# A change to a kernel

A Trainium2 kernel in raw Bass. Each change is traced through the code before it is run; then its result is given, and at the end why.

## The inputs

The reference program's inputs, by name, type and shape:

~~~text
L0_attn_u: float32 [8, 512, 128]
L0_attn_dt: float32 [64]
L0_attn_A: float32 [64]
L0_attn_Bmat: float32 [128, 64]
L0_attn_C: float32 [64, 128]
L0_attn_D: float32 [128]
L0_attn_norm_w: float32 [128]
L0_ffn_w_red: float32 [128, 16]
L0_ffn_wg: float32 [8, 16]
L0_ffn_W1: float32 [8, 128, 256]
L0_ffn_b1: float32 [8, 256]
L0_ffn_W2: float32 [8, 256, 128]
L0_ffn_b2: float32 [8, 128]
L0_c: float32 [8, 128]
L0_wmod: float32 [128, 768]
L1_attn_Wq: float32 [1024, 128]
L1_attn_Wk: float32 [1024, 128]
L1_attn_Wv: float32 [1024, 128]
L1_attn_Wlr: float32 [32, 128]
L1_attn_Wbeta: float32 [32, 128]
L1_attn_Wo: float32 [128, 1024]
L1_attn_W_in_init: float32 [1, 64, 16, 64]
L1_attn_W_out_init: float32 [1, 64, 16, 64]
L1_ffn_Wg: float32 [128, 8]
L1_ffn_W1: float32 [8, 128, 512]
L1_ffn_b1: float32 [8, 512]
L1_ffn_W2: float32 [8, 512, 128]
L1_ffn_b2: float32 [8, 128]
L1_c: float32 [8, 128]
L1_wmod: float32 [128, 768]
~~~

## The kernel

This version passes the check below. Parts that the changes do not touch are left out, as marked.

~~~python
from contextlib import ExitStack
import concourse.bass as bass
from concourse import mybir
ALU = mybir.AluOpType
ACT = mybir.ActivationFunctionType
AX_X = mybir.AxisListType.X
F32 = mybir.dt.float32
BF16 = mybir.dt.bfloat16
I32 = mybir.dt.int32
ds = bass.ds
P = 128
B, L, C = 8, 512, 128
BP = B // 2
CH = 64
NC = L // CH
T = BP * NC
W8 = NC * C
S = 64
E = 8
F0 = 256
F1 = 512
CAP = 256
H, D = 16, 64
HP = H // 2
HD = H * D
TILES0 = T + E
GRP = 4
ACT_TILES = 5
LN_ONCE = (0, 1, 2, 6)
LN_EPS, RMS_EPS = 1e-5, 1e-6
BASE_LR, BASE_WD = 0.001, 0.9
SA, CA, GA, SB, CB, GB = range(6)
class Chain:
    def __init__(self, eng, sem):
        self.eng, self.sem, self.base, self.k = eng, sem, 0, 0
    def link(self, ins):
        ins.then_inc(self.sem, 1)
        self.k += 1
        self.eng.wait_ge(self.sem, self.base + self.k)
    def enter(self, i, per):
        self.outer, self.per = self.base + self.k, per
        self.base, self.k = self.outer + i * per, 0
    def step(self):
        assert self.k == self.per, (self.k, self.per)
        self.base, self.k = self.outer, 0
    def leave(self, n):
        if self.k:
            self.step()
        self.base = self.outer + n * self.per
def program(nc, A):
    ctx = ExitStack()
    with ctx:
        def sb(name, shape, dt=F32):
            return ctx.enter_context(nc.sbuf_tensor(name, shape, dt))
        def sem(name):
            return ctx.enter_context(nc.semaphore(name))
        x_sb = sb("x_sb", [P, T * C])
        mod = [sb(f"mod{l}", [P, BP * 6 * C]) for l in range(2)]
        ident = sb("ident", [P, P])
        ones_f = sb("ones_f", [P, P])
        hT = sb("hT", [P, (T + 1) * P])
        w_qkv = sb("w_qkv", [P, 3 * HD])
        w_o = sb("w_o", [P, HP * C])
        small = sb("small", [P, 512])
        masks = sb("masks", [P, 4 * P], BF16)
        before, before_own, all_ones, own_ones = (masks[:, n * P:(n + 1) * P] for n in range(4))
        iota_b = sb("iota_b", [P, CAP], BF16)
        consts = sb("consts", [P, 128])
        iota_t, first_w, edges, tile_no = (consts[:, a:b] for a, b in ((0, 40), (40, 48), (56, 88), (88, 120)))
        part_no, batch_bit = consts[:, 120:121], consts[:, 121:122]
        arena = sb("arena", [P, 31744])
        def view(at, n, dt=F32):
            v = arena[:, at:at + n]
            return v if dt is F32 else v.bitcast(dt)
        sums, var, rstd = small[:, 0:T], small[:, 32:32 + T], small[:, 64:64 + T]
        ln_eps, rms_eps = small[:, 96:97], small[:, 97:98]
        dt2, a2, dts, decay = (small[:, 98 + n:99 + n] for n in range(4))
        dt_terms = small[:, 102:106]
        psum = ctx.enter_context(nc.psum_tensor("psum", [P, 4096], F32))
        ps = [psum[:, 1024 * i:1024 * (i + 1)] for i in (0, 2, 1, 3)]
        xc = view(0, T * C)
        sq = view(4096, T * C)
        stats = view(8192, 6 * T)
        spread = view(8384, 3 * T)
        yg = [view(8704 + 1024 * u, W8) for u in range(2)]
        states = [view(12800 + L * u, L) for u in range(2)]
        xs = [view(10752 + 1024 * u, W8) for u in range(2)]
        a_bc = view(15872, L)
        nb = view(16384, S)
        bmat = view(16448, S)
        normw = view(16512, 1)
        cmat = view(16576, C)
        d_row = view(13824, 4 * C)
        ct = view(17000, 16)
        cth = view(17016, 16)
        st = [view(17100 + 512 * l, 512) for l in range(2)]
        wm = [view(18200 + 768 * l, 768) for l in range(2)]
        w1a, w2a, b1a, b2a = view(12288, E * F0), view(14336, E * F0), view(16384, E * F0), view(18432, E * C)
        logits, shifted, e_exp, pick, onehot, cum, rank = (view(19456 + 256 * n, T * E) for n in range(7))
        onehot_b = view(21504, T * E // 2, BF16)
        n_cmp = view(21632, 320)
        tile_hot = view(21952, T * 40)
        w_gate, wg_n, wg_s, wg_t, wred_t = view(23232, E), view(23240, 16), view(23256, 16), view(23272, E), view(23280, C)
        r_hot = view(0, T * P // 2, BF16)
        t_rhs = view(2048, T * 80 // 2, BF16)
        gx = [view(4096 + 512 * u, GRP * C) for u in range(2)]
        xg = view(5120, GRP * C)
        hb = view(5632, GRP * F0)
        hgT = view(6656, GRP * F0)
        o_st = [view(7680 + 512 * u, GRP * C) for u in range(2)]
        back = [view(21504 + 1024 * u, W8) for u in range(2)]
        route = sb("route", [P, 1024])
        mx, m2, slot_f, tile_f, row_f, score, e_sum, n_tiles, t_end, t_start = (route[:, 32 * n:32 * n + 32] for n in range(10))
        wk, pos, e_of, keep = (route[:, 320 + 64 * n:384 + 64 * n] for n in range(4))
        id_f = route[:, 576:656]
        ids_i = route[:, 656:696].bitcast(I32)
        t_exp_i = route[:, 696:736].bitcast(I32)
        slot_i = route[:, 736:800].bitcast(I32)
        tile_i = route[:, 800:832].bitcast(I32)
        t_exp_f = route[:, 864:904]
        w1s = [view(12288 + 512 * u, F1) for u in range(2)]
        w2s = view(19840, E * F1)
        b1t, b2b = view(14336, E * 4), view(14400, E * C)
        wg1 = view(15424, E)
        lg1, sh1, pr1 = view(15488, 256), view(15744, 256), view(16000, 256)
        oh1 = view(16256, 512)
        ohb1 = view(16768, 256, BF16)
        run1 = view(17024, 512)
        rk1, scr1 = view(17536, 512), view(18048, 512)
        own_t, both_t, off1 = view(18560, 64), view(18624, 64), view(18688, 64)
        rhs1 = view(18752, 1024, BF16)
        numbers = view(17024, 512, BF16)
        cnt1 = view(19776, 16)
        pos_hot = view(0, T * P, BF16)
        gx1 = [view(4096 + 256 * u, 2 * C) for u in range(2)]
        xg1 = view(5120, 2 * C)
        hg1 = [view(5632 + 1024 * u, 4 * 2 * C) for u in range(2)]
        back1 = view(0, 2 * BP * W8)
        o1_st = [view(7680 + 256 * u, 2 * C) for u in range(2)]
        h_dram = [nc.dram_tensor(f"h_rows{f}", (B * L, C), F32, kind="Internal").ap() for f in range(2)]
        o_dram = nc.dram_tensor("o_rows", (TILES0 * P, C), F32, kind="Internal").ap()
        y_dram = nc.dram_tensor("y_rows", (P + 2 * B * L, C), F32, kind="Internal").ap()
        w_lb = view(14336, S)
        own_f, parity = view(12288, P), view(12416, P)
        tg = [view(16384 + 512 * u, 512) for u in range(2)]
        t_tok = view(17408, T * 2 * H)
        rate_sums = view(18432, 64)
        rate_diag = view(18496, 1024)
        rate_row, rate_pair, rate_half = small[:, 432:464], small[:, 464:480], small[:, 480:496]
        qk = [view(2048 * u, 2048) for u in range(2)]
        th = [view(4096 + 1024 * u, 1024) for u in range(2)]
        vT = [view(6144 + 1024 * u, 1024) for u in range(2)]
        v_tok = [view(8192 + 1024 * u, 1024) for u in range(2)]
        p_tok, k_tok, g_tok = view(10240, 1024), view(11264, 1024), view(12288, 1024)
        oT, w_outT = view(13312, 1024), view(14336, 1024)
        zs_at, eye_at = 15360, 23488
        zs = [view(zs_at + 2048 * u, 2048) for u in range(2)]
        wd, lr = view(19456, 1024), view(20480, 1024)
        eye = view(eye_at, D)
        w_in = [view(23552 + 2048 * bp, 1024) for bp in range(BP)]
        w_out = [view(24576 + 2048 * bp, 1024) for bp in range(BP)]
        y_gated = small[:, 128:256]
        z_max = small[:, 256:288]
        z_sum, z_rec = ([small[:, 288 + 64 * k + 32 * u:320 + 64 * k + 32 * u] for u in range(2)] for k in range(2))
        s_sum = small[:, 416:432]
        phase_end, passed = sem("phase_end"), sem("passed")
        x_in, c_in, wm_in, a0_in = sem("x_in"), sem("c_in"), sem("wm_in"), sem("a0_in")
        stats_done, difference_made = sem("stats_done"), sem("difference_made")
        consts_made, dve_step, pool_step = sem("consts_made"), sem("dve_step"), sem("pool_step")
        cond_tanh, cond_spread = sem("cond_tanh"), sem("cond_spread")
        mod_mm, mod_out = sem("mod_mm"), sem("mod_out")
        ln_var, ln_std, ln_rates, ln_normed, ln_scaled = (sem("ln_" + n) for n in ("var", "std", "rates", "normed", "scaled"))
        h_ready, h_turned, hT_ready = (sem(n) for n in ("h_ready", "h_turned", "hT_ready"))
        a0_exp, a0_par, a0_sq, a0_sum, a0_rms, a0_rec, a0_normed, a0_up, a0_scan, a0_spread, a0_y, a0_gated, a0_added = (
            sem("a0_" + n) for n in ("exp", "par", "sq", "sum", "rms", "rec", "normed", "up", "scan", "spread", "y", "gated", "added"))
        a1_w, wlb_in = sem("a1_w"), sem("wlb_in")
        rt_mm, rt_tanh, rt_sum, rt_spread, rt_wd, rt_lr, rt_tok, rt_tok_tanh = (
            sem("rt_" + n) for n in ("mm", "tanh", "sum", "spread", "wd", "lr", "tok", "tok_tanh"))
        pe_z, pe_a, pe_vt, pe_kt, pe_pv, pe_pq, pe_pk, pe_pt, pe_ow, pe_gout, pe_y, pe_gin = (
            sem("pe_" + n) for n in ("z", "a", "vt", "kt", "pv", "pq", "pk", "pt", "ow", "gout", "y", "gin"))
        w_set, eye_set = sem("w_set"), sem("eye_set")
        z_maxed, z_added, pa_done, s_done, am_done = (sem(n) for n in ("z_maxed", "z_added", "pa_done", "s_done", "am_done"))
        z_centered, z_summed, pk_norm, pq_norm, silu_q, silu_k, g_done, wout_new, y_scaled, win_new = (
            sem(n) for n in ("z_centered", "z_summed", "pk_norm", "pq_norm", "silu_q", "silu_k", "g_done", "wout_new", "y_scaled", "win_new"))
        z_exp, vT_out, tanh_q, tanh_k, vtok_out, ktok_out, ptok_out, oT_out, woutT_out = (
            sem(n) for n in ("z_exp", "vT_out", "tanh_q", "tanh_k", "vtok_out", "ktok_out", "ptok_out", "oT_out", "woutT_out"))
        v_scaled, k_scaled, wout_dec, win_dec, x_added = (sem(n) for n in ("v_scaled", "k_scaled", "wout_dec", "win_dec", "x_added"))
        h_stored = sem("h_stored")
        lg_mm, lg_out, ex_done, oh_done, cnt_done, rhs_ready, ids_mm, gw = (
            sem(n) for n in ("lg_mm", "lg_out", "ex_done", "oh_done", "cnt_done", "rhs_ready", "ids_mm", "gw"))
        f0_w, f1_b = sem("f0_w"), sem("f1_b")
        f1_w = [sem(f"f1_w{u}") for u in range(2)]
        y_zeroed, y_scattered, o1_free, y_sum, y_second, x_final = (
            sem(n) for n in ("y_zeroed", "y_scattered", "o1_free", "y_sum", "y_second", "x_final"))
        y_in = [sem(f"y_in{bp}") for bp in range(BP)]
        gathered = [sem(f"gathered{u}") for u in range(2)]
        x_turned, xg_ready, h_mm, hb_ready, hg_ready, hg_turned, hgT_ready, o_mm, o_ready = (
            sem("ex_" + n) for n in ("x_turned", "xg_ready", "h_mm", "hb_ready", "hg_ready", "hg_turned", "hgT_ready", "o_mm", "o_ready"))
        o_stored = [sem(f"o_stored{u}") for u in range(2)]
        back_in = [sem(f"back_in{u}") for u in range(2)]
        back_used, hot_made = sem("back_used"), sem("hot_made")
        out_sem = sem("out_sem")
        block = ctx.enter_context(nc.Block())
        def tiles(ap, i, n=NC):
            return ap[:, ds(i * (n * C), n * C)].rearrange("p (t c) -> p t c", c=C)
        def mod_of(l, bp, j):
            return mod[l][:, ds(bp * (6 * C) + j * C, C)]
        def over_tiles(ap, n=NC):
            return ap.unsqueeze(1).to_broadcast([P, n, C])
        def finish(eng, n):
            eng.drain().then_inc(phase_end, 1)
            eng.wait_ge(phase_end, 5 * n)
        def after(eng, sem, n):
            if n > 0:
                eng.wait_ge(sem, n)
        def tile_of(t):
            return t % BP * NC + t // BP
        def slot(r, j):
            return 4 * (j // 2) + 2 * r + j % 2
        def apart(eng):
            eng.sem_inc(passed, 1)
        def experts_of(eng, g):
            four = eng.value_load(t_exp_i[0:1, ds(g, 1)], min_val=0, max_val=E ** GRP - 1)
            return [((four >> (3 * t)) & (E - 1)).with_bounds(min_val=0, max_val=E - 1) for t in range(GRP)]
        @block.sync
        def _(sp):
            for b in range(B):
                bp, be = divmod(b, 2)
                sp.dma_start(x_sb[be * CH:(be + 1) * CH, bp * W8:(bp + 1) * W8].rearrange("p (t c) -> p t c", c=C),
                             A["L0_attn_u"][b].rearrange("(t p) c -> p t c", p=CH)).then_inc(x_in, 16)
            for l in range(2):
                sp.dma_start(ct[:, 8 * l:8 * l + 8], A[f"L{l}_cT"]).then_inc(c_in, 16)
                sp.dma_start(wm[l], A[f"L{l}_wmod"]).then_inc(wm_in, 16)
            col = lambda v: v.rearrange("(a b) -> a b", b=1)
            row = lambda v: v.rearrange("(a b) -> a b", a=1)
            for be in range(2):
                half = slice(be * S, be * S + S)
                sp.dma_start(dt2[half], col(A["L0_attn_dt"])).then_inc(a0_in, 16)
                sp.dma_start(a2[half], col(A["L0_attn_A"])).then_inc(a0_in, 16)
                sp.dma_start(cmat[half], A["L0_attn_C"]).then_inc(a0_in, 16)
            sp.dma_start(bmat, A["L0_attn_Bmat"]).then_inc(a0_in, 16)
            sp.dma_start(normw, col(A["L0_attn_norm_w"])).then_inc(a0_in, 16)
            sp.dma_start(d_row[0:1, :].rearrange("a (k c) -> a k c", c=C),
                         row(A["L0_attn_D"]).unsqueeze(1).to_broadcast([1, 4, C])).then_inc(a0_in, 16)
            sp.dma_start(wg_s[0:E, :], A["L0_ffn_wg"]).then_inc(gw, 16)
            sp.dma_start(wred_t[0:16, :], A["L0_ffn_w_redT"]).then_inc(gw, 16)
            for n, w in enumerate(("Wq", "Wk", "Wv")):
                sp.dma_start(w_qkv[:, n * HD:(n + 1) * HD], A[f"L1_attn_{w}T"]).then_inc(a1_w, 16)
            wo4 = A["L1_attn_WoT"].rearrange("(j e r d) c -> e r d j c", e=2, r=2, d=D)
            for q in range(2):
                for r in range(2):
                    sp.dma_start(w_o[r * D:(r + 1) * D, q * 512:(q + 1) * 512].rearrange("d (j c) -> d j c", c=C),
                                 wo4[q ^ r, r]).then_inc(a1_w, 16)
            finish(sp, 1)
            for bp in range(BP):
                for be in range(2):
                    half = slice(be * 512, be * 512 + 512)
                    for r in range(2):
                        sp.dma_start(w_in[bp][r * D:(r + 1) * D, half].rearrange("d (p c) -> d p c", c=D),
                                     A["W_inT"].rearrange("(p r) d c -> r d p c", r=2)[r]).then_inc(w_set, 16)
                        for g in range(2):
                            for q in range(2):
                                sp.dma_start(w_out[bp][q * D:(q + 1) * D, half].rearrange("d (g r j c) -> d g r j c", g=2, r=2, c=D)[:, g, r],
                                             A["W_out"].rearrange("(g j e r) d c -> g e r d j c", g=2, e=2, r=2)[g, q ^ r, r]
                                             ).then_inc(w_set, 16)
            finish(sp, 2)
            def store_h(f, k):
                with sp.Fori(0, BP) as bp:
                    sp.wait_ge(h_ready, bp + (4 * k + 1))
                    sp.dma_start(h_dram[f][ds(bp * (NC * P), NC * P), :].rearrange("(t p) c -> p t c", p=P),
                                 tiles(xc, bp)).then_inc(h_stored, 16)
            sp.dma_start(w1a.rearrange("c (e f) -> c e f", e=E), A["L0_ffn_W1"].rearrange("e c f -> c e f")).then_inc(f0_w, 16)
            sp.dma_start(w2a.rearrange("r (e j c) -> r e j c", e=E, j=2),
                         A["L0_ffn_W2"].rearrange("e (j r) c -> r e j c", r=P)).then_inc(f0_w, 16)
            sp.dma_start(b1a, A["L0_ffn_b1"].rearrange("(a e) f -> a (e f)", a=1).to_broadcast([P, E * F0])).then_inc(f0_w, 16)
            sp.dma_start(b2a, A["L0_ffn_b2"].rearrange("(a e) f -> a (e f)", a=1).to_broadcast([P, E * C])).then_inc(f0_w, 16)
            store_h(0, 1)
            finish(sp, 3)
            finish(sp, 4)
            with sp.Fori(0, TILES0 // GRP // 2) as i:
                for u in range(2):
                    g = i * 2 + u
                    sp.wait_ge(o_ready, g * GRP + GRP)
                    sp.dma_start(o_dram[ds(g * (GRP * P), GRP * P), :].rearrange("(t p) c -> p t c", p=P),
                                 o_st[u].rearrange("p (t c) -> p t c", c=C)).then_inc(o_stored[u], 16)
            for u in range(2):
                sp.wait_ge(o_stored[u], 16 * (TILES0 // GRP // 2) + 16)
            finish(sp, 5)
            sp.dma_start(w_lb[:, 0:32], A["L1_attn_WlrT"]).then_inc(wlb_in, 16)
            sp.dma_start(w_lb[:, 32:64], A["L1_attn_WbetaT"]).then_inc(wlb_in, 16)
            finish(sp, 6)
            for n in range(2 * BP):
                r0 = P + n * NC * P
                sp.dma_start(y_dram[r0:r0 + NC * P, :].rearrange("(t p) c -> p t c", p=P),
                             hT[:, T * P:(T + 1) * P].unsqueeze(1).to_broadcast([P, NC, C])).then_inc(y_zeroed, 16)
            finish(sp, 7)
            sp.dma_start(wg1, A["L1_ffn_Wg"]).then_inc(gw, 16)
            sp.dma_start(b1t, A["L1_b1_cols"]).then_inc(f1_b, 16)
            sp.dma_start(b2b, A["L1_ffn_b2"].rearrange("(a e) f -> a (e f)", a=1).to_broadcast([P, E * C])).then_inc(f1_b, 16)
            def expert_weights(e, u):
                sp.dma_start(w1s[u], A["L1_ffn_W1"].rearrange("e c f -> (e c) f")[ds(e * C, C), :]).then_inc(f1_w[u], 16)
            for u in range(2):
                expert_weights(u, u)
            store_h(1, 3)
            sp.dma_start(w2s.rearrange("r (e j c) -> r e j c", e=E, j=4),
                         A["L1_ffn_W2"].rearrange("e (j r) c -> r e j c", r=P)).then_inc(f1_b, 16)
            finish(sp, 8)
            with sp.Fori(1, E // 2) as i:
                for u in range(2):
                    e = i * 2 + u
                    sp.wait_ge(h_mm, e + (TILES0 - 1))
                    expert_weights(e, u)
            finish(sp, 9)
            for bp in range(BP):
                for k in range(2):
                    r0 = P + k * B * L + bp * NC * P
                    sp.dma_start(back1[:, (2 * bp + k) * W8:(2 * bp + k + 1) * W8].rearrange("p (t c) -> p t c", c=C),
                                 y_dram[r0:r0 + NC * P, :].rearrange("(t p) c -> p t c", p=P)).then_inc(y_in[bp], 16)
            for b in range(B):
                bp, be = divmod(b, 2)
                sp.wait_ge(x_final, bp + 1)
                sp.dma_start(A["out"][b].rearrange("(t p) c -> p t c", p=CH),
                             x_sb[be * CH:(be + 1) * CH, bp * W8:(bp + 1) * W8].rearrange("p (t c) -> p t c", c=C)
                             ).then_inc(out_sem, 16)
            finish(sp, 10)
            sp.wait_ge(out_sem, 16 * B)
        @block.gpsimd
        def _(pool):
            chain = Chain(pool, pool_step)
            chain.link(pool.memset(ident[:, :], 0.0))
            chain.link(pool.memset(ones_f[:, :], 1.0))
            chain.link(pool.memset(ln_eps, LN_EPS))
            chain.link(pool.memset(rms_eps, RMS_EPS))
            chain.link(pool.memset(hT[:, T * P:(T + 1) * P], 0.0))
            chain.link(pool.affine_select(out=ident[:, :], in_=ident[:, :], compare_op=ALU.not_equal, fill=1.0, base=0,
                               pattern=[[-1, P]], channel_multiplier=1))
            chain.link(pool.memset(masks[:, :], 1.0))
            chain.link(pool.memset(part_no, 0.0))
            chain.link(pool.affine_select(out=masks[:, 0:2 * P].rearrange("q (k p) -> q k p", k=2), in_=masks[:, 0:2 * P].rearrange("q (k p) -> q k p", k=2),
                               compare_op=ALU.is_gt, fill=0.0, base=0, pattern=[[0, 2], [1, P]], channel_multiplier=-1))
            chain.link(pool.memset(before_own[0:CH, CH:P], 0.0))
            chain.link(pool.memset(own_ones[0:CH, CH:P], 0.0))
            chain.link(pool.memset(own_ones[CH:P, 0:CH], 0.0))
            imprecise = dict(allow_small_or_imprecise_dtypes=True)
            chain.link(pool.iota(iota_b[:, :], pattern=[[1, CAP]], base=0, channel_multiplier=0, **imprecise))
            chain.link(pool.iota(iota_t, pattern=[[1, 40]], base=0, channel_multiplier=0, **imprecise))
            chain.link(pool.iota(first_w, pattern=[[-1, E]], base=E, channel_multiplier=0, **imprecise))
            chain.link(pool.iota(edges, pattern=[[P, T]], base=0, channel_multiplier=0, **imprecise))
            chain.link(pool.iota(tile_no, pattern=[[1, T]], base=0, channel_multiplier=0, **imprecise))
            chain.link(pool.iota(part_no, pattern=[[0, 1]], base=0, channel_multiplier=1, **imprecise))
            chain.link(pool.memset(rate_row, 0.0))
            chain.link(pool.affine_select(out=rate_row[0:32, :], in_=rate_row[0:32, :], compare_op=ALU.not_equal, fill=1.0, base=0,
                                          pattern=[[-1, 2 * H]], channel_multiplier=1))
            chain.link(pool.memset(batch_bit[0:CH], 0.0))
            chain.link(pool.memset(batch_bit[CH:P], 1.0))
            pool.sem_inc(consts_made, 1)
            for u in range(2):
                chain.link(pool.memset(xs[u], 0.0))
                pool.sem_inc(o_stored[u], 16)
            finish(pool, 1)
            def add_shift(l, k, j):
                with pool.Fori(0, BP) as bp:
                    pool.wait_ge(ln_scaled, bp + (4 * min(k, 2) + 1))
                    pool.tensor_tensor(tiles(xc, bp), tiles(xc, bp), over_tiles(mod_of(l, bp, j)), ALU.add).then_inc(h_ready, 1)
            add_shift(0, 0, SA)
            with pool.Fori(0, 2) as i:
                for u in range(2):
                    bp = i * 2 + u
                    pool.wait_ge(a0_gated, bp + 1)
                    pool.tensor_tensor(tiles(x_sb, bp), tiles(x_sb, bp), yg[u].rearrange("p (t c) -> p t c", c=C), ALU.add
                                       ).then_inc(a0_added, 1)
            finish(pool, 2)
            def rows_of(table, n):
                return bass.IndirectOffsetOnAxis(ap=table[:, n:n + 1], axis=0)
            def gather_back():
                for bp in range(BP):
                    u = bp % 2
                    pool.wait_ge(back_used, bp + 1)
                    apart(pool)
                    for t in range(NC):
                        pool.indirect_dma_start(back[u][:, t * C:(t + 1) * C], None, o_dram[:, :], rows_of(slot_i, bp * NC + t),
                                                bounds_check=TILES0 * P - 1, oob_is_err=False).then_inc(back_in[u], 16)
            add_shift(0, 1, SB)
            finish(pool, 3)
            finish(pool, 4)
            pool.wait_ge(h_stored, 64)
            for g in range(TILES0 // GRP):
                u = g % 2
                pool.wait_ge(x_turned, g + 1)
                apart(pool)
                for t in range(GRP):
                    pool.indirect_dma_start(gx[u][:, t * C:(t + 1) * C], None, h_dram[0][:, :], rows_of(ids_i, g * GRP + t),
                                            bounds_check=B * L - 1, oob_is_err=False).then_inc(gathered[u], 16)
            finish(pool, 5)
            gather_back()
            finish(pool, 6)
            pool.tensor_copy(eye[0:D, :], ident[0:D, 0:D])
            pool.tensor_copy(eye[D:P, :], ident[D:P, D:P]).then_inc(eye_set, 1)
            pool.wait_ge(w_set, 16 * 80)
            def decay(w, k, t, done):
                w4 = w[t % BP].rearrange("r (b p c) -> r b p c", b=2, c=D)
                d4 = wd[:, tile_of(t) * 32:tile_of(t) * 32 + 32].rearrange("r (b k p) -> r k b p", b=2, k=2)[:, k]
                pool.tensor_tensor(w4, w4, d4.unsqueeze(3).to_broadcast([P, 2, HP, D]), ALU.mult).then_inc(done, 1)
            def decay_out(t):
                pool.wait_ge(pe_ow, t + 1)
                after(pool, wout_new, t - 3)
                decay(w_out, 1, t, wout_dec)
            def decay_in(t):
                pool.wait_ge(pe_z, 2 * t + 2)
                after(pool, win_new, t - 3)
                decay(w_in, 0, t, win_dec)
            def rate(x, k, t, done):
                x3 = x.rearrange("r (h d) -> r h d", d=D)
                pool.tensor_tensor(x3, x3, lr[:, tile_of(t) * 32 + k * H:tile_of(t) * 32 + k * H + H].unsqueeze(2).to_broadcast([P, H, D]),
                                   ALU.mult).then_inc(done, 1)
            def scale_v(t):
                pool.wait_ge(vtok_out, t + 1)
                rate(v_tok[t % 2], 1, t, v_scaled)
            def scale_k(t):
                pool.wait_ge(ktok_out, t + 1)
                rate(k_tok, 0, t, k_scaled)
            def normalise_p(t, k, done):
                pool.wait_ge(z_summed, t + 1)
                z4 = zs[t % 2].rearrange("r (s k b n) -> r s k b n", s=8, k=2, b=2)[:, :, k]
                r3 = z_rec[t % 2].rearrange("r (s k b) -> r s k b", s=8, k=2)[:, :, k]
                pool.tensor_tensor(z4, z4, r3.unsqueeze(3).to_broadcast([P, 8, 2, CH]), ALU.mult).then_inc(done, 1)
            def make_g(t):
                pool.wait_ge(am_done, t + 1)
                pool.tensor_tensor(g_tok, g_tok, p_tok, ALU.mult).then_inc(g_done, 1)
            def add_y(t):
                pool.wait_ge(y_scaled, t + 1)
                x = x_sb[:, tile_of(t) * C:(tile_of(t) + 1) * C]
                pool.tensor_tensor(x, x, y_gated, ALU.add).then_inc(x_added, 1)
            for i in range(-1, T + 1):
                if 0 <= i - 1 < T:
                    add_y(i - 1)
                if 0 <= i < T:
                    decay_out(i)
                if 0 <= i < T:
                    scale_k(i)
                if 0 <= i + 1 < T:
                    normalise_p(i + 1, 0, pq_norm)
                if 0 <= i < T:
                    decay_in(i)
                if 0 <= i < T:
                    make_g(i)
                if 0 <= i + 1 < T:
                    normalise_p(i + 1, 1, pk_norm)
                if 0 <= i + 1 < T:
                    scale_v(i + 1)
            finish(pool, 7)
            add_shift(1, 3, SB)
            finish(pool, 8)
            pool.wait_ge(h_stored, 128)
            def fetch_rows(e):
                pool.wait_ge(x_turned, e + (TILES0 // GRP + 1))
                apart(pool)
                for t in range(2):
                    pool.indirect_dma_start(gx1[e % 2][:, t * C:(t + 1) * C], None, h_dram[1][:, :], rows_of(ids_i, e + E * t),
                                            bounds_check=B * L - 1, oob_is_err=False).then_inc(gathered[e % 2], 16)
            def scatter_rows(e, t):
                after(pool, y_scattered, e * 32 + t * 16)
                apart(pool)
                pool.indirect_dma_start(y_dram[:, :], rows_of(ids_i, e + (2 * E + E * t)), o1_st[e % 2][:, t * C:(t + 1) * C], None,
                                        bounds_check=P + 2 * B * L - 1, oob_is_err=False).then_inc(y_scattered, 16)
            for e in range(3):
                fetch_rows(e)
            pool.sem_inc(o1_free, 2)
            pool.wait_ge(y_zeroed, 32 * BP)
            for e in range(E):
                pool.wait_ge(o_ready, e + (TILES0 + 1))
                scatter_rows(e, 0)
                if e:
                    pool.sem_inc(o1_free, 1)
                if e + 3 < E:
                    fetch_rows(e + 3)
                scatter_rows(e, 1)
            pool.wait_ge(y_scattered, 32 * E)
            finish(pool, 9)
            with pool.Fori(0, BP) as bp:
                pool.wait_ge(y_sum, bp + 1)
                pool.tensor_tensor(tiles(x_sb, bp), tiles(x_sb, bp), tiles(back1, bp * 2), ALU.add).then_inc(x_final, 1)
            finish(pool, 10)
        @block.scalar
        def _(act):
            act.wait_ge(c_in, 32)
            act.activation(cth, ct, ACT.Tanh, scale=0.5).then_inc(cond_tanh, 1)
            def modulations_out(l):
                for bp in range(BP):
                    n = BP * l + bp
                    act.wait_ge(mod_mm, n + 1)
                    act.activation(mod[l][:, bp * 6 * C:(bp + 1) * 6 * C], ps[n % 4][:, 0:6 * C],
                                   ACT.Copy).then_inc(mod_out, 1)
            modulations_out(0)
            act.wait_ge(a0_in, 16 * 9)
            act.activation(dt_terms[:, 0:1], dt2, ACT.Exp, scale=-1.0).then_inc(a0_exp, 1)
            act.wait_ge(a0_par, 1)
            act.activation(decay, dt_terms[:, 3:4], ACT.Exp, scale=-1.0).then_inc(a0_exp, 1)
            modulations_out(1)
            finish(act, 1)
            def normalise(k):
                act.wait_ge(ln_var, LN_ONCE[k] + 1)
                act.activation(rstd, var, ACT.Sqrt, bias=ln_eps, scale=1.0 / C).then_inc(ln_std, 1)
                act.wait_ge(ln_rates, LN_ONCE[k] + 1)
                with act.Fori(0, BP) as bp:
                    for t in range(ACT_TILES):
                        last = act.activation(xc[:, ds(bp * W8 + t * C, C)], x_sb[:, ds(bp * W8 + t * C, C)], ACT.Identity,
                                              scale=rstd[:, ds(bp * NC + t, 1)], bias=sums[:, ds(bp * NC + t, 1)])
                    last.then_inc(ln_normed, 1)
            normalise(0)
            def square(bp):
                act.wait_ge(h_ready, bp + 1)
                act.activation(tiles(sq, bp), tiles(xc, bp), ACT.Square).then_inc(a0_sq, 1)
            def spread_states(bp):
                u = bp % 2
                act.wait_ge(a0_scan, bp + 1)
                if bp >= 2:
                    act.wait_ge(a0_y, bp - 1)
                for be in range(2):
                    half = slice(be * S, be * S + S)
                    last = act.activation(xs[u][half, :].rearrange("r (t e n) -> r t e n", e=2, n=CH)[:, :, be, :],
                                          states[u][half, :].rearrange("r (t n) -> r t n", n=CH), ACT.Copy)
                last.then_inc(a0_spread, 1)
            square(0)
            for bp in range(BP):
                act.wait_ge(a0_sum, bp + 1)
                act.activation(spread[:, bp * NC:(bp + 1) * NC], spread[:, bp * NC:(bp + 1) * NC], ACT.Sqrt, bias=rms_eps,
                               scale=1.0 / C).then_inc(a0_rms, 1)
                if bp + 1 < BP:
                    square(bp + 1)
                act.wait_ge(h_turned, bp + 1)
                act.activation(hT[:, bp * W8:(bp + 1) * W8].rearrange("c (e t n) -> c t e n", e=2, n=CH),
                               ps[bp % 2][:, :].rearrange("c (t e n) -> c t e n", e=2, n=CH), ACT.Copy).then_inc(hT_ready, 1)
                if bp:
                    spread_states(bp - 1)
            spread_states(BP - 1)
            finish(act, 2)
            def out_of_turn(k):
                with act.Fori(0, 2) as i:
                    for u in range(2):
                        bp = i * 2 + u
                        act.wait_ge(h_turned, bp + (4 * k + 1))
                        act.activation(hT[:, ds(bp * W8, W8)], ps[u][:, :], ACT.Copy).then_inc(hT_ready, 1)
            act.wait_ge(gw, 33)
            act.activation(wg_n[0:E, 0:1], wg_t[0:E, 0:1], ACT.Sqrt).then_inc(gw, 1)
            normalise(1)
            out_of_turn(1)
            finish(act, 3)
            act.wait_ge(oh_done, 1)
            act.activation(e_exp, shifted, ACT.Exp).then_inc(ex_done, 1)
            finish(act, 4)
            with act.Fori(0, TILES0 // GRP // 2) as i:
                for u in range(2):
                    act.wait_ge(hb_ready, i * (2 * GRP) + (u + 1) * GRP)
                    act.activation(hb, hb, ACT.Gelu).then_inc(hg_ready, 1)
            finish(act, 5)
            def rate_tanh(n):
                act.wait_ge(rt_mm, n + 1)
                if n >= 2:
                    act.wait_ge(rt_sum, n - 1)
                act.activation(tg[n % 2][0:32, :], ps[3][0:32, n % 2 * 512:(n % 2 + 1) * 512], ACT.Tanh, scale=0.5
                               ).then_inc(rt_tanh, 1)
            def turned_out(bp):
                act.wait_ge(h_turned, 2 * BP + bp + 1)
                act.activation(hT[:, bp * W8:(bp + 1) * W8], ps[bp % 2][:, :], ACT.Copy).then_inc(hT_ready, 1)
            def rates(bp):
                for n in (2 * bp, 2 * bp + 1):
                    rate_tanh(n)
                act.wait_ge(rt_tok, bp + 1)
                act.activation(t_tok[:, bp * 256:(bp + 1) * 256], ps[2][:, bp % 2 * 512:bp % 2 * 512 + 256], ACT.Tanh, scale=0.5
                               ).then_inc(rt_tok_tanh, 1)
            for bp in range(BP):
                act.wait_ge(ln_var, LN_ONCE[2] + bp + 1)
                now = slice(bp * NC, (bp + 1) * NC)
                act.activation(rstd[:, now], var[:, now], ACT.Sqrt, bias=ln_eps, scale=1.0 / C).then_inc(ln_std, 1)
                if bp:
                    turned_out(bp - 1)
                act.wait_ge(ln_rates, LN_ONCE[2] + bp + 1)
                for t in range(bp * NC, (bp + 1) * NC):
                    last = act.activation(xc[:, t * C:(t + 1) * C], x_sb[:, t * C:(t + 1) * C], ACT.Identity,
                                          scale=rstd[:, t:t + 1], bias=sums[:, t:t + 1])
                last.then_inc(ln_normed, 1)
                if bp:
                    rates(bp - 1)
            turned_out(BP - 1)
            rates(BP - 1)
            finish(act, 6)
            def v_out(t):
                act.wait_ge(pe_pv, t + 1)
                after(act, pe_a, t - 1)
                act.activation(vT[t % 2], ps[0], ACT.Copy).then_inc(vT_out, 1)
            def v_tok_out(t):
                act.wait_ge(pe_vt, t + 1)
                after(act, pe_gout, t - 1)
                act.activation(v_tok[t % 2], ps[1], ACT.Copy).then_inc(vtok_out, 1)
            def q_tanh(t):
                act.wait_ge(pe_pq, t + 1)
                after(act, silu_q, t)
                act.activation(th[0], ps[1], ACT.Tanh, scale=0.5).then_inc(tanh_q, 1)
            def k_tanh(t):
                act.wait_ge(pe_pk, t + 1)
                after(act, silu_k, t)
                act.activation(th[1], ps[3], ACT.Tanh, scale=0.5).then_inc(tanh_k, 1)
            def exponentials(t, jh):
                z = zs[t % 2][:, jh * 1024:(jh + 1) * 1024]
                act.wait_ge(z_centered, 2 * t + jh + 1)
                act.activation(z, z, ACT.Exp, scale=0.5).then_inc(z_exp, 1)
            def p_tok_out(t):
                act.wait_ge(pe_pt, t + 1)
                after(act, g_done, t)
                after(act, pe_gout, t)
                act.activation(p_tok, ps[3], ACT.Copy).then_inc(ptok_out, 1)
            def k_tok_out(t):
                act.wait_ge(pe_kt, t + 1)
                after(act, pe_gin, t)
                act.activation(k_tok, ps[2], ACT.Copy).then_inc(ktok_out, 1)
            def of_states(k):
                return psum[:, 0:2048].rearrange("r (g k c) -> r k g c", k=2, c=D)[:, k]
            def w_outT_out(t):
                act.wait_ge(pe_ow, t + 1)
                after(act, pe_a, t)
                act.activation(w_outT.rearrange("r (g c) -> r g c", c=D), of_states(1), ACT.Copy).then_inc(woutT_out, 1)
            def oT_of(t):
                act.wait_ge(pe_ow, t + 1)
                after(act, pe_y, t)
                act.activation(oT.rearrange("r (g c) -> r g c", c=D), of_states(0), ACT.Copy).then_inc(oT_out, 1)
# ... lines 627 to 664 left out
            for bp in range(BP):
                act.wait_ge(y_in[bp], 32)
                for t in range(NC):
                    at = (2 * bp + 1) * W8 + t * C
                    last = act.activation(back1[:, at:at + C], back1[:, at:at + C], ACT.Copy,
                                          scale=wk[:, T + bp * NC + t:T + bp * NC + t + 1])
                last.then_inc(y_second, 1)
            finish(act, 10)
        @block.vector
        def _(dve):
# ... lines 675 to 681 left out
            def statistics():
                with dve.Fori(0, BP) as bp:
                    for t in range(NC):
                        last = dve.bn_stats(stats[:, ds(bp * (NC * 6) + t * 6, 6)], x_sb[:, ds(bp * W8 + t * C, C)])
                    last.then_inc(stats_done, 1)
# ... lines 687 to 711 left out
            def rate_sum(n):
                dve.wait_ge(rt_tanh, n + 1)
                dve.tensor_reduce(rate_sums[0:32, n * 8:(n + 1) * 8], tg[n % 2][0:32, :].rearrange("r (g n) -> r g n", n=CH),
                                  AX_X, ALU.add).then_inc(rt_sum, 1)
# ... lines 716 to 745 left out
            def sum_squares(bp):
                dve.wait_ge(a0_sq, bp + 1)
                dve.tensor_reduce(spread[:, bp * NC:(bp + 1) * NC], tiles(sq, bp), AX_X, ALU.add).then_inc(a0_sum, 1)
            def rms_norm(bp):
                rec = spread[:, bp * NC:(bp + 1) * NC]
                dve.wait_ge(a0_rms, bp + 1)
                dve.reciprocal(rec, rec).then_inc(a0_rec, 1)
                dve.wait_ge(a0_rec, bp + 1)
                dve.tensor_tensor(tiles(xc, bp), tiles(xc, bp), rec.unsqueeze(2).to_broadcast([P, NC, C]), ALU.mult
                                  ).then_inc(a0_normed, 1)
            def scan(bp):
                u = bp % 2
                dve.wait_ge(a0_up, bp + 1)
                if bp >= 2:
                    dve.wait_ge(a0_spread, bp - 1)
                dve.tensor_tensor_scan(states[u], a_bc, ps[2][:, u * L:(u + 1) * L], 0.0, ALU.mult, ALU.add).then_inc(a0_scan, 1)
            def gate(bp):
                u = bp % 2
                dve.wait_ge(a0_y, bp + 1)
                if bp >= 2:
                    dve.wait_ge(a0_added, bp - 1)
                dve.tensor_tensor(yg[u].rearrange("p (t c) -> p t c", c=C), ps[3][:, :].rearrange("p (t c) -> p t c", c=C),
                                  over_tiles(mod_of(0, bp, GA)), ALU.mult).then_inc(a0_gated, 1)
# ... lines 769 to 779 left out
            def logits_out(f, dst):
                dve.wait_ge(lg_mm, f + 1)
                dve.tensor_copy(dst, ps[2][:, 0:T * E]).then_inc(lg_out, 1)
# ... lines 783 to 854 left out
            def add_bias1(g):
                of = experts_of(dve, g)
                for t, e in enumerate(of):
                    dve.wait_ge(h_mm, g * GRP + (t // 2 * 2 + 2))
                    dve.tensor_tensor(hb[:, t * F0:(t + 1) * F0], ps[1][:, t * F0:(t + 1) * F0], b1a[:, ds(e * F0, F0)],
                                      ALU.add).then_inc(hb_ready, 1)
            def turned_out(g):
                dve.wait_ge(hg_turned, g + 1)
                dve.tensor_copy(hgT, ps[2][:, :]).then_inc(hgT_ready, 1)
            def add_bias2(g, u, n):
                of = experts_of(dve, g)
                dve.wait_ge(o_stored[u], n * 16 + 16)
                dve.wait_ge(o_mm, g * GRP + GRP)
                for t, e in enumerate(of):
                    dve.tensor_tensor(o_st[u][:, t * C:(t + 1) * C], ps[3][:, t * C:(t + 1) * C], b2a[:, ds(e * C, C)],
                                      ALU.add).then_inc(o_ready, 1)
            def rows_out(g):
                dve.wait_ge(x_turned, g + 3)
                dve.tensor_copy(xg, ps[0][:, 0:GRP * C]).then_inc(xg_ready, 1)
# ... lines 874 to 903 left out
            def scale_and_shift(bp):
                dve.wait_ge(ln_normed, 2 * BP + bp + 1)
                chain.link(dve.tensor_tensor(tiles(xc, bp), tiles(xc, bp), over_tiles(mod_of(1, bp, CA)), ALU.mult))
                dve.tensor_tensor(tiles(xc, bp), tiles(xc, bp), over_tiles(mod_of(1, bp, SA)), ALU.add).then_inc(h_ready, 1)
# ... lines 908 to 940 left out
            def q_silu(t):
                dve.wait_ge(tanh_q, t + 1)
                after(dve, pe_z, 2 * t - 2)
                dve.scalar_tensor_tensor(qk[t % 2][:, 0:1024], th[0], 1.0, ps[1], ALU.add, ALU.mult).then_inc(silu_q, 1)
            def k_silu(t):
                dve.wait_ge(tanh_k, t + 1)
                after(dve, pe_z, 2 * t - 2)
                after(dve, pe_kt, t - 1)
                dve.scalar_tensor_tensor(qk[t % 2][:, 1024:2048], th[1], 1.0, ps[3], ALU.add, ALU.mult).then_inc(silu_k, 1)
            def maxima(t, jh):
                dve.wait_ge(pe_z, 2 * t + jh + 1)
                dve.tensor_reduce(z_max[:, 16 * jh:16 * jh + 16], h3(ps[2 + jh]), AX_X, ALU.max).then_inc(z_maxed, 1)
            def centre(t, jh):
                dve.wait_ge(z_maxed, 2 * t + jh + 1)
                after(dve, pe_pt, t - 1)
                after(dve, pe_ow, t - 1)
                dve.tensor_tensor(h3(zs[t % 2][:, jh * 1024:(jh + 1) * 1024]), h3(ps[2 + jh]),
                                  z_max[:, 16 * jh:16 * jh + 16].unsqueeze(2).to_broadcast([P, 16, CH]), ALU.subtract).then_inc(z_centered, 1)
            def add_up(t, jh):
                dve.wait_ge(z_exp, 2 * t + jh + 1)
                dve.tensor_reduce(z_sum[t % 2][:, 16 * jh:16 * jh + 16], h3(zs[t % 2][:, jh * 1024:(jh + 1) * 1024]), AX_X, ALU.add
                                  ).then_inc(z_added, 1)
            def invert(t):
                dve.wait_ge(z_added, 2 * t + 2)
                after(dve, pk_norm, t - 1)
                after(dve, pq_norm, t - 1)
                dve.reciprocal(z_rec[t % 2], z_sum[t % 2]).then_inc(z_summed, 1)
            def weigh(t):
                dve.wait_ge(pe_a, t + 1)
                dve.wait_ge(ptok_out, t + 1)
                after(dve, pe_gin, t)
                dve.tensor_tensor(g_tok, p_tok, ps[0], ALU.mult).then_inc(pa_done, 1)
            def mean(t):
                dve.wait_ge(pa_done, t + 1)
                dve.tensor_reduce(s_sum, h3(g_tok), AX_X, ALU.add).then_inc(s_done, 1)
            def difference(t):
                dve.wait_ge(s_done, t + 1)
                dve.tensor_tensor(h3(g_tok), h3(ps[0]), s_sum.unsqueeze(2).to_broadcast([P, H, D]), ALU.subtract).then_inc(am_done, 1)
            def update_out(t):
                dve.wait_ge(pe_gout, t + 1)
                dve.wait_ge(wout_dec, t + 1)
                dve.tensor_tensor(w_out[t % BP], w_out[t % BP], ps[1], ALU.add).then_inc(wout_new, 1)
            def update_in(t):
                dve.wait_ge(pe_gin, t + 1)
                dve.wait_ge(win_dec, t + 1)
                dve.tensor_tensor(w_in[t % BP], w_in[t % BP], ps[0], ALU.add).then_inc(win_new, 1)
            def gate_y(t):
                dve.wait_ge(pe_y, t + 1)
                after(dve, x_added, t)
                dve.tensor_tensor(y_gated, ps[1][:, 0:C], mod_of(1, t % BP, GA), ALU.mult).then_inc(y_scaled, 1)
# ... lines 991 to 1102 left out
            def slot_rows_out(e):
                dve.wait_ge(x_turned, e + (TILES0 // GRP + 3))
                dve.tensor_copy(xg1, ps[0][:, 0:2 * C]).then_inc(xg_ready, 1)
            def results_out(e, u):
                dve.wait_ge(o1_free, e + 1)
                dve.wait_ge(o_mm, e + (TILES0 + 1))
                dve.tensor_tensor(o1_st[u].rearrange("p (t c) -> p t c", c=C),
                                  ps[3][:, u * 512:u * 512 + 2 * C].rearrange("p (t c) -> p t c", c=C),
                                  over_tiles(b2b[:, ds(e * C, C)], 2), ALU.add).then_inc(o_ready, 1)
# ... lines 1112 to 1121 left out
            for bp in range(BP):
                dve.wait_ge(y_in[bp], 32)
                b3 = [back1[:, (2 * bp + k) * W8:(2 * bp + k + 1) * W8].rearrange("p (t c) -> p t c", c=C) for k in range(2)]
                chain.link(dve.tensor_tensor(b3[0], b3[0], wk[:, bp * NC:(bp + 1) * NC].unsqueeze(2).to_broadcast([P, NC, C]),
                                             ALU.mult))
                dve.wait_ge(y_second, bp + 1)
                chain.link(dve.tensor_tensor(b3[0], b3[0], b3[1], ALU.add))
                dve.tensor_tensor(b3[0], b3[0], over_tiles(mod[1][:, (bp * 6 + GB) * C:(bp * 6 + GB + 1) * C]), ALU.mult
                                  ).then_inc(y_sum, 1)
            finish(dve, 10)
        @block.tensor
        def _(pe):
# ... lines 1134 to 1146 left out
            def turn(bp, k):
                pe.wait_ge(h_ready, 4 * k + bp + 1)
                if bp >= 2:
                    pe.wait_ge(hT_ready, 4 * k + bp - 1)
                for t in range(NC):
                    mm = pe.transpose(ps[bp % 2][:, t * P:(t + 1) * P], xc[:, bp * W8 + t * C:bp * W8 + (t + 1) * C], ident[:, :])
                mm.then_inc(h_turned, 1)
            def read_states(bp):
                if bp:
                    pe.wait_ge(a0_gated, bp)
                for n in range(2):
                    pe.matmul(ps[3][:, n * 4 * C:(n + 1) * 4 * C], ones_f[0:1, 0:P], d_row[0:1, :], start=True, stop=False)
                pe.wait_ge(a0_spread, bp + 1)
                for t in range(NC):
                    mm = pe.matmul(ps[3][:, t * C:(t + 1) * C], xs[bp % 2][:, t * P:(t + 1) * P], cmat, start=False,
                                   stop=(t % 4 == 3))
                mm.then_inc(a0_y, 1)
# ... lines 1164 to 1207 left out
            def turn_x(g, u, n):
                pe.wait_ge(gathered[u], n * (16 * GRP) + 16 * GRP)
                for t in range(GRP):
                    mm = pe.transpose(ps[0][:, t * P:(t + 1) * P], gx[u][:, t * C:(t + 1) * C], ident[:, :])
                mm.then_inc(x_turned, 1)
            def first_product(g):
                of = experts_of(pe, g)
                pe.wait_ge(xg_ready, g + 1)
                for t, e in enumerate(of):
                    pe.matmul(ps[1][:, t * F0:(t + 1) * F0], xg[:, t * P:(t + 1) * P], w1a[:, ds(e * F0, F0)],
                              start=True, stop=True).then_inc(h_mm, 1)
            def turn_hidden(g):
                pe.wait_ge(hg_ready, g + 1)
                for t in range(2 * GRP):
                    mm = pe.transpose(ps[2][:, t * P:(t + 1) * P], hb[:, t * P:(t + 1) * P], ident[:, :])
                mm.then_inc(hg_turned, 1)
# ... lines 1224 to 1272 left out
            def project(t, j, bank, done):
                at = tile_of(t) * P
                for p in range(HP):
                    mm = pe.matmul(ps[bank][:, p * P:(p + 1) * P], w_qkv[:, j * HD + p * P:j * HD + (p + 1) * P], hT[:, at:at + P],
                                   start=True, stop=True)
                mm.then_inc(done, 1)
            def half(q):
                return slice(q * D, q * D + D)
            def col(*at):
                n = 0
                for k, size in at:
                    n = n * size + k
                return slice(n * D, n * D + D)
            def heads(js):
                for j in js:
                    for e in range(2):
                        for be in range(2):
                            for r in range(2):
                                yield j, e, be, r, r ^ e, 2 * j + e, slot(r, j)
            def pairs(js):
                for j in js:
                    for be in range(2):
                        for e in range(2):
                            for r in range(2):
                                yield j, e, be, r, r ^ e, 2 * j + e, slot(r, j)
            def states_q(t):
                for j, e, be, r, q, p, s in pairs(range(4)):
                    at = zs_at + 2048 * (t % 2) + s * 256 + be * D
                    o_and_eye = arena[half(q), at:2 * eye_at - at].rearrange("r (k x) -> r k x", k=2)[:, :, 0:D]
                    mm = pe.matmul(ps[2 * q][half(r), (j * 2 + be) * P:(j * 2 + be + 1) * P].rearrange("r (k n) -> r k n", k=2),
                                   w_out[t % BP][half(q), col((be, 2), (s, 8))], o_and_eye, start=True, stop=True)
                mm.then_inc(pe_ow, 1)
            def y_of(t):
                pe.wait_ge(oT_out, t + 1)
                for n in range(HP):
                    mm = pe.matmul(ps[1][:, 0:C], oT[:, n * P:(n + 1) * P], w_o[:, n * C:(n + 1) * C], start=(n == 0), stop=(n == HP - 1))
                mm.then_inc(pe_y, 1)
# ... lines 1310 to 1323 left out
            def k_turn(t):
                pe.wait_ge(silu_k, t + 1)
                for p in range(HP):
                    mm = pe.transpose(ps[2][:, p * P:(p + 1) * P], qk[t % 2][:, 1024 + p * P:1024 + (p + 1) * P], ident[:, :])
                mm.then_inc(pe_kt, 1)
# ... lines 1329 to 1335 left out
            def v_turn(t):
                pe.wait_ge(vT_out, t + 1)
                for p in range(HP):
                    mm = pe.transpose(ps[1][:, p * P:(p + 1) * P], vT[t % 2][:, p * P:(p + 1) * P], ident[:, :])
                mm.then_inc(pe_vt, 1)
# ... lines 1341 to 1439 left out
            def turn_slots(e, u, n):
                pe.wait_ge(gathered[u], n * 32 + (16 * TILES0 // 2 + 32))
                for t in range(2):
                    mm = pe.transpose(ps[0][:, t * P:(t + 1) * P], gx1[u][:, t * C:(t + 1) * C], ident[:, :])
                mm.then_inc(x_turned, 1)
            def slots_first(e, u, n):
                pe.wait_ge(f1_w[u], n * 16 + 16)
                pe.wait_ge(xg_ready, e + (g0 + 1))
                for j in range(4):
                    mm = pe.matmul(ps[1 + u][:, j * 256:(j + 1) * 256], w1s[u][:, j * P:(j + 1) * P], xg1, start=True, stop=True)
                mm.then_inc(h_mm, 1)
# ... lines 1451 to 1472 left out
INS = ["L0_attn_u", "L0_attn_dt", "L0_attn_A", "L0_attn_Bmat", "L0_attn_C", "L0_attn_D", "L0_attn_norm_w",
# ... lines 1474 to 1488 left out
def kernel(**inputs):
    import numpy as np
    import concourse.bacc as bacc
    from concourse.bass_utils import run_bass_kernel_spmd
    nc = bacc.Bacc("TRN2", target_bir_lowering=False, num_devices=1)
    arrays = layouts(inputs)
    A = {n: nc.dram_tensor(f"in_{n}", a.shape, mybir.dt.from_np(a.dtype), kind="ExternalInput").ap()
         for n, a in arrays.items()}
    A["out"] = nc.dram_tensor("out_x", (B, L, C), F32, kind="ExternalOutput").ap()
# ... lines 1498 to 1501 left out
~~~

## The check

Each version is built for the chip and then run in the instruction-level simulator with its race detector on. The run must end, and the outputs must be finite and agree with the reference within bounds. A version can fail by a data race, a semaphore race, a deadlock, NaN or inf, wrong values, a read of memory that it has not written, or a refusal by the build. The simulator fills memory that was never written with NaN and refuses most reads of bytes that still belong to an earlier tile.

## Change 1, to the kernel above

~~~diff
--- before.py
+++ after.py
@@ -459,8 +459,6 @@
                     pool.indirect_dma_start(gx1[e % 2][:, t * C:(t + 1) * C], None, h_dram[1][:, :], rows_of(ids_i, e + E * t),
                                             bounds_check=B * L - 1, oob_is_err=False).then_inc(gathered[e % 2], 16)
             def scatter_rows(e, t):
-                after(pool, y_scattered, e * 32 + t * 16)
-                apart(pool)
                 pool.indirect_dma_start(y_dram[:, :], rows_of(ids_i, e + (2 * E + E * t)), o1_st[e % 2][:, t * C:(t + 1) * C], None,
                                         bounds_check=P + 2 * B * L - 1, oob_is_err=False).then_inc(y_scattered, 16)
             for e in range(3):
@@ -469,12 +467,14 @@
             pool.wait_ge(y_zeroed, 32 * BP)
             for e in range(E):
                 pool.wait_ge(o_ready, e + (TILES0 + 1))
+                apart(pool)
                 scatter_rows(e, 0)
+                scatter_rows(e, 1)
                 if e:
+                    pool.wait_ge(y_scattered, e * 32)
                     pool.sem_inc(o1_free, 1)
                 if e + 3 < E:
                     fetch_rows(e + 3)
-                scatter_rows(e, 1)
             pool.wait_ge(y_scattered, 32 * E)
             finish(pool, 9)
             with pool.Fori(0, BP) as bp:
~~~

### Trace

1. Hunk 1: `scatter_rows` loses `after(pool, y_scattered, e * 32 + t * 16)` and `apart(pool)`. It still writes `y_dram[:, :]` through `ids_i`, reads `o1_st[e % 2]`, and adds 16 to `y_scattered`. Hunk 2: in the expert loop, one `apart` follows the `o_ready` wait, both scatters are issued back to back, and `pool.wait_ge(y_scattered, e * 32)` guards `sem_inc(o1_free, 1)` from e = 1. `fetch_rows(e + 3)` now follows both scatters.

2. Does the `o_ready` wait still cover both reads? `results_out` writes both C-wide halves of `o1_st[u]` in one instruction, then increments `o_ready`. The wait `o_ready >= e + (TILES0 + 1)`, 41 for e = 0, is taken before either scatter. The read after write is closed by that line.

3. Are the zero rows landed first? `pool.wait_ge(y_zeroed, 32 * BP)` asks for 128, and eight stores of 16 give exactly 128. That is the full total, so the zeroing precedes every scatter.

4. Trip e = 0 by hand: wait `o_ready` 41, scatter (0,0), scatter (0,1), no wait between; `if e` is false; `fetch_rows(3)`. Before the change, (0,1) waited for `y_scattered >= 16`, the whole count of (0,0). What now orders the two writes to DRAM? Both leave from the Pool queue, but the Trainium skill's DMA page says that nothing orders DMAs across the 16 engines, and that a later descriptor on the same engine may finish its write first. The completion semaphore ordered them, and the waits that used it here are gone.

5. Do the two destinations meet? Each names the whole `y_dram[:, :]` with row numbers known only at run time, columns e + 16 and e + 24 of `ids_i`. The tensor has P rows ahead of the 2·B·L result rows, and the zeroing starts at row P. Those P rows look like a place for empty slots. If so, two scatters with an empty slot on one partition could name the same row. The lines that fill `ids_i` are left out, so disjointness is not shown. With 8 experts of 256 slots against 4096 tokens, slots may well all be filled, in which case the actual rows could be unique. By declared access, the two writes cover one tensor and are unordered.

6. Trip e = 1: wait `o_ready` 42, issue (1,0) and (1,1), then wait `y_scattered >= 32`. Four DMAs can be in flight, worth 64. Does 32 prove that expert 0 has been read out? No: 20 from expert 0 and 12 from expert 1 also make 32. The same page warns that two DMAs in flight sharing a semaphore can satisfy such a wait before the earlier has landed. This wait is met by different increments, so it is a semaphore race too.

7. What follows it? `o1_free` starts at 2; trip 1 makes it 3, and `results_out(2)` waits for `o1_free >= 3` before writing `o1_st[0]`. Scatter (0,0) or (0,1) may still be reading `o1_st[0]`, a second unordered access.

8. Middle trip e = 4: 160 have been issued and the wait is for 128, with the same ambiguity as in step 6. Last trip e = 7: the wait is for 224 out of 256, then `pool.wait_ge(y_scattered, 32 * E)` asks for all 256. That total is unambiguous, so the later reads into `back1` after `finish` see landed rows.

9. Does moving `fetch_rows` create a cycle? For e = 1 it needs `x_turned`, fed by PE through gathers already issued for experts 0 to 2. The new wait needs only scatters already issued. `o1_free` gets 2 + 7 = 9 increments against a last need of 8. No deadlock appears.

10. `gx1` reuse: `fetch_rows(e + 3)` waits for its own `x_turned` count, which is unaltered, and keeps its own `apart`. Shapes, operands and space are unchanged.

11. Ranking: the first fault met is the pair of scatters into `y_dram` in trip 0, unordered from the first expert on; the ambiguous wait at 32 in trip 1 and the reuse of `o1_st[0]` come after. If the detector compares actual rows and they are unique, the semaphore race would be named instead. The forecast is a data race on `y_dram`, with the semaphore race as the close alternative.

Verdict before the run: it fails with a data race (chance of passing: 6 in 100).

### Result

The version failed with a semaphore race.

~~~text
SemaphoreRace: Pool (I-1380) waits for semaphore $203 y_scattered >= 32, which can be met by Pool (I-1359) (incremented it to 16), Pool (I-1362) (incremented it to 32) and also by Pool (I-1375) (incremented it to 48), Pool (I-1378) (incremented it to 64): on hardware the wait may pass after either.
~~~

## Trying a fix

Step 6 found it: at e = 1, `y_scattered >= 32` on $203 follows both new scatters, so expert 1's I-1375 and I-1378 can stand in for expert 0's I-1359 and I-1362. The wait must precede `scatter_rows(e, 0)`; the pair stays back to back. No other printed wait repeats the slip.

~~~diff
--- before.py
+++ after.py
@@ -468,9 +468,9 @@
             for e in range(E):
                 pool.wait_ge(o_ready, e + (TILES0 + 1))
+                after(pool, y_scattered, e * 32)
                 apart(pool)
                 scatter_rows(e, 0)
                 scatter_rows(e, 1)
                 if e:
-                    pool.wait_ge(y_scattered, e * 32)
                     pool.sem_inc(o1_free, 1)
                 if e + 3 < E:
~~~

At trip e exactly e * 32 has been issued when the wait stands, so later increments are ordered after it, and `o1_free` rises only once expert e - 1 is read out. Counts stay 9 for `o1_free` and 256 for `y_scattered`, with no cycle. The risk is step 4's: both scatters of one expert remain unordered on `y_dram`, harmless only if their rows differ. The first message named no data race there, which favours a pass moderately. Chance of passing: 66 in 100.

The patched version passed the check.

The run confirms the count: each wait precedes later increments (not run on a chip). The patch cures the fault with more order than needed, giving up the overlap of neighbouring experts' scatters. "The wait must precede `scatter_rows(e, 0)`" holds only for a threshold of `e * 32` on one semaphore; a wait after the pair for `e * 32 + 32`, the whole count issued by then, or one semaphore per `o1_st` half would also do. A clash in the first P rows is never read back.

## Why change 1 failed

An increment that a wait did not count is harmless if ordered after the wait or after the increments it counted; expert e's were neither. Before the change, `after(pool, y_scattered, e * 32 + t * 16)` preceded each scatter. The Trainium skill's DMA page reports stale data when DMAs in flight share a semaphore. A chip can be harmed (not run): `results_out` may overwrite `o1_st[0]` while it is being read.

The trace in hindsight. Step 6 reached the cause with sound numbers. Step 11 went wrong by putting the unordered writes into `y_dram` above it. That ranking rested on step 5's "By declared access, the two writes cover one tensor", which gave no support for the view that the detector counts two indirect writes to one tensor as overlapping.

The patched version still issues `scatter_rows(e, 0)` and `scatter_rows(e, 1)` with no wait between, so that pair was not a failure under this check. The pass does not prove the rows distinct on a chip, and the lines that fill `ids_i` are left out. The printed read-back starts at `r0 = P + k * B * L + bp * NC * P`, so an overlap confined to the first P rows would never be read; step 5 did not follow that line.

The ambiguous wait was certain from the printed increments alone, while the row overlap was only conjecture, so the former should have ranked first. Step 7's reuse of `o1_st[0]` is a consequence of the same wait, and moving that wait ahead of the pair removes it.

To carry over. When a change moves a DMA completion wait below the issue of later DMAs on the same semaphore, compare the threshold with the total issued by then. If it is smaller, increments from a later transfer can meet it unless they are ordered after the increments that it counts, so rank that above an overlap of run-time rows that is only supposed.
